# A change to a kernel

A Trainium2 kernel in raw Bass. Each change is traced through the code before it is run; then its result is given, and at the end why.

## The inputs

From the reference program:

~~~python
kernel_name = 'mk_flamingo_gated_d1_seqx_r4_c8a348'
~~~

The reference program's inputs, by name, type and shape:

~~~text
x: float32 [4, 512, 256]
ctx_1024: float32 [4, 512, 256]
g_xattn: float32 [1]
g_ffn: float32 [1]
L0_xattn_wq: float32 [1024, 256]
L0_xattn_wk: float32 [1024, 256]
L0_xattn_wv: float32 [1024, 256]
L0_xattn_wo: float32 [256, 1024]
L0_ffn_shared_up: float32 [2, 128, 256]
L0_ffn_shared_down: float32 [2, 256, 128]
L0_ffn_routed_up: float32 [16, 128, 256]
L0_ffn_routed_down: float32 [16, 256, 128]
L0_ffn_router_w: float32 [16, 256]
~~~

## The kernel

This version passes the check below. Parts that the changes do not touch are left out, as marked.

~~~python
from contextlib import ExitStack
import numpy as np
from concourse import mybir
F32 = mybir.dt.float32
F32R = mybir.dt.float32r
ALU = mybir.AluOpType
ACT = mybir.ActivationFunctionType
AX_X = mybir.AxisListType.X
P = 128
B, L, D = 4, 512, 256
H, DH, W = 16, 64, 64
QUAD = 32
ROPE_BASE = 10000.0
KC = D // P
TT = L // P
G = 4
GD = G * DH
GROUPS = H // G
UNITS = B * GROUPS
CHUNKS = UNITS * G
NS, NR, TOPK = 2, 16, 4
NE = NS + NR
SENT = 8 - TOPK
EPS = 1e-5
SCALE = float(DH) ** -0.5
MASKED = -1e30
PIECE = KC * D
WPIECES = 4 * GROUPS
RAW = 4
WARM_UP = 3
BUFS = 4
ORDER = [("k", 0), ("v", 0), ("q", 0), ("k", 1), ("q", 1), ("v", 1), ("q", 2), ("k", 2), ("v", 2), ("y", 0),
         ("q", 3), ("k", 3), ("v", 3), ("y", 1), ("y", 2), ("y", 3)]
PIECE_OF = {name: i for i, name in enumerate(ORDER)}
LO_ON_V = (0, 1, 2, 4, 6, 7, 8, 10, 12, 14, 16, 18, 20)
OPENED = 5
CLOSING = 61
WEIGHT_STEPS = {5: 9, 6: 10, 7: 11, 8: 12, 9: 13, 11: 14, 13: 15, 41: 16, 45: 17, 49: 18, 51: 19, 53: 20, 55: 21}
PRELOADED = 4
def products(stationary, moving):
    (sh, sl), (mh, ml) = stationary, moving
    return ((sh, mh), (sh, ml), (sl, mh))
def build(nc, x_d, ctx_d, gx_d, gf_d, w_d, e_d, rw_d, cos_d, sin_d, mask_d, ident_d, out_d):
    with ExitStack() as ctx:
        def sb(name, shape, dt=F32):
            return ctx.enter_context(nc.sbuf_tensor(name, shape, dt))
        def sem(name):
            return ctx.enter_context(nc.semaphore(name))
        x = sb("x", [P, B, TT, D])
        wh = sb("wh", [P, NE, PIECE], F32R)
        wl = sb("wl", [P, NE, PIECE], F32R)
        raw = sb("raw", [P, RAW, PIECE])
        xTh = [sb(f"xTh{i}", [P, KC, L], F32R) for i in range(2)]
        xTl = [sb(f"xTl{i}", [P, KC, L], F32R) for i in range(2)]
        craw = sb("craw", [P, KC, L])
        cos = sb("cos", [P, L])
        sin = sb("sin", [P, L])
        mask = sb("mask", [P, 2, P])
        ident = sb("ident", [P, P])
        xn = sb("xn", [P, TT, D])
        stats = sb("stats", [P, TT, 6])
# ... lines 62 to 104 left out
        gT_d = nc.dram_tensor("gate_scratch", (B, NR, L), F32).ap()
        ring = [ctx.enter_context(nc.psum_tensor(f"ring{i}", [P, 2, L], F32)) for i in range(2)]
        psS = [ctx.enter_context(nc.psum_tensor(f"psS{i}", [P, TT, P], F32)) for i in range(2)]
        psT = ctx.enter_context(nc.psum_tensor("psT", [P, TT, P], F32))
        psO = ctx.enter_context(nc.psum_tensor("psO", [P, L], F32))
        in_x = [sem(f"in_x{b}") for b in range(B)]
        in_x0 = [sem(f"in_x0_{half}") for half in range(2)]
        in_ctx = sem("in_ctx")
        in_ctx0 = [sem(f"in_ctx0_{kc}") for kc in range(KC)]
        in_raw = [sem(f"in_raw{i}") for i in range(RAW)]
        in_ident, in_rope = sem("in_ident"), sem("in_rope")
        in_const = sem("in_const")
        idle_set = sem("idle_set")
# ... lines 118 to 143 left out
        up_pe, f_gelu, f_mul = sem("up_pe"), sem("f_gelu"), sem("f_mul")
        f_hi, f_lo, down_pe = sem("f_hi"), sem("f_lo"), sem("down_pe")
        z_out, out_done = sem("z_out"), sem("out_done")
        def slot(i):
            return i if i < NE else i - NE
        def expert_piece(e):
            return WPIECES + e
# ... lines 151 to 180 left out
        transposed = {2 * p + 3: 2 * p for p in range(CHUNKS // 2)}
        experts = [(b, e) for b in range(B) for e in range(NE)]
        N = len(experts)
        after = {n: [] for n in range(N + 2)}
        for e in range(NS + PRELOADED, NE):
            after[e - PRELOADED].append(("w", expert_piece(e)))
        for b in range(B - 1):
            for e, kind in ((4, "stat"), (6, "norm_a"), (7, "norm_b"), (9, "xT"), (10, "r"), (11, "rexp"),
                            (12, "pick_a"), (13, "pick_b"), (15, "gT")):
                in_part = kind in ("stat", "norm_a", "norm_b", "xT")
                after[b * NE + e].append((kind, b + 1 + (B if in_part else 0)))
            after[b * NE + 15] += [("spread", 4 * (b + 1) + quarter) for quarter in range(4)]
        for b in range(B):
            after[b * NE + NE + 1].append(("z", b))
        in_ring = ("xT", "q", "k", "v", "y", "r", "gT")
        opening = [("k", 0), ("v", 0), ("q", 0), ("k", 1), ("q", 1), ("v", 1), ("q", 2)]
# ... lines 197 to 201 left out
        def banks(job):
            if job in ring_at:
                r = ring[ring_at[job] % 2]
                return [r[:, 0, :], r[:, 1, :]]
            if job == ("gT", 0):
                return [psS[0][:, :, :].rearrange("p t c -> p (t c)")]
            return [psT[:, :, :].rearrange("p t c -> p (t c)"),
                    psO[:, :]]
        def both_banks(job):
            return ring[ring_at[job] % 2]
        def rotated(kind, u, pair=1):
            if kind == "k":
                return 2 * u + pair + 1
            return pair + 1 if u == 0 else u + 2
        def joined(kind, u, pair=1):
            return 2 * u + pair + 1 if kind == "k" or u < 2 else u + 3
        def rotations(kind, u):
            if kind == "k" or u == 0:
                return [(rotated(kind, u, pair), slice(pair, pair + 1)) for pair in range(2)]
            return [(rotated(kind, u), slice(0, 2))]
        def released(job):
            kind, n = job
            return {"xT": (xT_lo, n + 1), "q": (qk_mul[0], rotated("q", n)), "k": (qk_mul[1], rotated("k", n)),
                    "v": (v_out, n + 1), "y": (y_out, n + 1),
                    "r": (r_sub, n + 1), "gT": (gT_out, n + 1)}[kind]
        def fillings(u):
            return u // 2 + 1
        def side(j):
            return 0 if j < B else (j - B) % 2
        def wait_w_lo(eng, i):
            on_v = sum(n <= i for n in LO_ON_V)
            if i in LO_ON_V:
                eng.wait_ge(w_lo_v, on_v)
            else:
                eng.wait_ge(w_lo_p, i + 1 - on_v)
        def wait_slot_free(eng, i):
            if i >= NE:
                kind, g = ORDER[slot(i)]
                eng.wait_ge(y_pe if kind == "y" else v_pe, (B - 1) * GROUPS + g + 1)
        def gated_parts(n):
            if n < NS:
                return xTh[1][:, n, :], xTl[1][:, n, :]
            return oTh[:, n % 2, :], oTl[:, n % 2, :]
        def sums(b, half):
            if b % 2:
                return ring[1][:, half, :]
            return psS[half][:, :, :].rearrange("p t c -> p (t c)")
        consts = 16 * 4
        block = ctx.enter_context(nc.Block())
        @block.sync
        def _(sp):
            def load_piece(i):
                if i >= RAW:
                    sp.wait_ge(w_hi, i - RAW + 1)
                    wait_w_lo(sp, i - RAW)
                src = w_d[i] if i < WPIECES else e_d[i - WPIECES]
                sp.dma_start(raw[:, i % RAW, :], src).then_inc(in_raw[i % RAW], 16)
            def load_ctx(b):
                sp.wait_ge(c_lo, b + 1)
                sp.dma_start(craw[:, :, :], ctx_d[b]).then_inc(in_ctx, 16)
            def shift_values(u):
                sp.wait_ge(v_out, u + 1)
                sp.dma_start(v_sh[W:P, u % 2, :, :], v_al[0:W, u % 2, :, :]).then_inc(v_in[u % 2], 16)
                sp.dma_start(v_sh[0:W, u % 2, 1:TT, :],
                             v_al[W:P, u % 2, 0:TT - 1, :]).then_inc(v_in[u % 2], 16)
            def spread_gates(n):
                b, quarter = divmod(n, 4)
                if quarter == 0:
                    sp.wait_ge(gT_out, b + 1)
                    sp.dma_start(gT_d[b], gT).then_inc(gT_dram, 16)
                    sp.wait_ge(gT_dram, 16 * (b + 1))
                for r in range(quarter * NR // 4, (quarter + 1) * NR // 4):
                    if b:
                        sp.wait_ge(f_mul, (b - 1) * NR + r + 1)
                    elif r == 0:
                        sp.wait_ge(qk_rot[0], joined("q", UNITS - 1))
                        sp.wait_ge(qk_rot[1], joined("k", UNITS - 1))
                    elif r == 4:
                        sp.wait_ge(s_pe, CHUNKS)
                        sp.wait_ge(s_exp, CHUNKS)
                    sp.dma_start(gate_bc[:, r, :],
                                 gT_d[b, r].partition_broadcast(P)).then_inc(gate_in[r], 16)
            load_piece(0)
            for kc in range(KC):
                sp.dma_start(craw[:, kc, :], ctx_d[0][:, kc, :]).then_inc(in_ctx0[kc], 16)
            for half in range(2):
                part = slice(2 * half, 2 * half + 2)
                sp.dma_start(x[:, 0, part, :], x_d[0][:, part, :]).then_inc(in_x0[half], 16)
            load_piece(1)
            sp.dma_start(ident[:, :], ident_d).then_inc(in_ident, 16)
            load_piece(2)
            sp.dma_start(cos[:, :], cos_d).then_inc(in_rope, 16)
            sp.dma_start(sin[:, :], sin_d).then_inc(in_rope, 16)
            load_piece(3)
            for dst, src in ((mask[:, :, :], mask_d), (rw[:, :, :], rw_d),
                             (gates_in[:, 0:1], gx_d.partition_broadcast(P)),
                             (gates_in[:, 1:2], gf_d.partition_broadcast(P))):
                sp.dma_start(dst, src).then_inc(in_const, 16)
            def store(b):
                for t in range(TT):
                    sp.wait_ge(z_out, TT * b + t + 1)
                    sp.dma_start(out_d[b][:, t, :], x[:, b, t, :]).then_inc(out_done, 16)
            def do(job):
                kind, n = job
                if kind == "w" and n + RAW < WPIECES + NE:
                    load_piece(n + RAW)
                elif kind == "q" and n % GROUPS == 0 and n // GROUPS + 1 < B:
                    b = n // GROUPS + 1
                    sp.dma_start(x[:, b, :, :], x_d[b]).then_inc(in_x[b], 16)
                    load_ctx(b)
                elif kind == "v":
                    shift_values(n)
                elif kind == "spread":
                    spread_gates(n)
                elif kind == "z":
                    store(n)
            for job in [("w", 0), ("w", 1), ("w", 2), ("w", 3), ("v", 0), ("w", 4), ("w", 5), ("w", 6),
                        ("q", 0), ("v", 1), ("w", 7), ("w", 8)]:
                do(job)
            for c, jobs in steps:
                for job in jobs:
                    do(job)
            for quarter in range(4):
                do(("spread", quarter))
            for n in range(2, N + 2):
                for job in after[n]:
                    do(job)
            sp.wait_ge(out_done, 16 * TT * B)
        @block.gpsimd
        def _(pool):
            links = [0]
            def link(ins):
                links[0] += 1
                ins.then_inc(pool_link, 1)
                pool.wait_ge(pool_link, links[0])
            pool.memset(idle[:, :], 0.0).then_inc(idle_set, 1)
            pool.memset(kT[:, :, :, 0:W], 0.0)
            pool.memset(v_sh[0:W, :, 0, :], 0.0)
            pool.memset(pr[:, :, NR:], -1.0)
            pool.memset(mhalf[:, :], -0.5).then_inc(pool_init, 1)
            pool.wait_ge(pool_init, 1)
            def rotate_q(n):
                part = swap[:, 0, :, :]
                pool.wait_ge(qk_swap[0], rotated("q", n))
                link(pool.tensor_tensor(part, part, sin[:, :].unsqueeze(1).to_broadcast(part.shape),
                                        ALU.mult))
                pool.wait_ge(qk_mul[0], rotated("q", n))
                pool.tensor_tensor(qT[:, n % 2, :, :], qT[:, n % 2, :, :], part,
                                   ALU.add).then_inc(qk_rot[0], 1)
            def rotate_pair(i, n, pair):
                part = swap[:, i, pair, :]
                dst = (qT, kT)[i][:, n % 2, pair, W * i:W * i + L]
                pool.wait_ge(qk_swap[i], rotated("qk"[i], n, pair))
                link(pool.tensor_tensor(part, part, sin[:, :], ALU.mult))
                pool.wait_ge(qk_mul[i], rotated("qk"[i], n, pair))
                pool.tensor_tensor(dst, dst, part, ALU.add).then_inc(qk_rot[i], 1)
            def divide(c):
                pool.wait_ge(s_inv, c + 1)
                pool.tensor_tensor(prob[:, c % BUFS, :, :], prob[:, c % BUFS, :, :],
                                   rinv[:, c % BUFS, :].unsqueeze(2).to_broadcast([P, TT, P]),
                                   ALU.mult).then_inc(s_norm, 1)
            def do(job):
                kind, n = job
                if kind == "w" and n not in LO_ON_V:
                    pool.wait_ge(w_hi, n + 1)
                    pool.tensor_tensor(wl[:, slot(n), :], raw[:, n % RAW, :],
                                       wh[:, slot(n), :].bitcast(F32),
                                       ALU.subtract).then_inc(w_lo_p, 1)
                elif kind == "ctx":
                    pool.wait_ge(c_hi, n + 2)
                    pool.tensor_tensor(xTl[1][:, :, :], craw[:, :, :], xTh[1][:, :, :].bitcast(F32),
                                       ALU.subtract).then_inc(c_lo, 1)
                elif kind == "stat":
                    pool.wait_ge(ln_stat, n + 1)
                    if n:
                        pool.wait_ge(ln_norm, n)
                    power = pool.tensor_tensor(rstd[:, :], vare[:, :], mhalf[:, :], ALU.pow)
                    if n == 0:
                        power.then_inc(ln_rstd, 1)
                        return
                    link(power)
                    pool.tensor_tensor(shift[:, :], nmean[:, :], rstd[:, :], ALU.mult).then_inc(ln_rstd, 1)
            do(("stat", 0))
            pool.wait_ge(ln_norm, 1)
            do(("w", 3))
            pool.wait_ge(in_rope, 32)
            rotate_pair(1, 0, 0)
            rotate_pair(1, 0, 1)
            rotate_pair(0, 0, 0)
            rotate_pair(0, 0, 1)
            do(("w", 5))
            divide(0)
            rotate_pair(1, 1, 0)
            divide(1)
            rotate_pair(0, 1, 0)
            rotate_pair(0, 1, 1)
            divide(2)
            rotate_pair(1, 1, 1)
            divide(3)
            for c, jobs in steps:
                u, k = divmod(c, G)
                if k == 1 and u + 1 < UNITS:
                    rotate_q(u + 1)
                if k == 2 and u + 1 < UNITS:
                    rotate_pair(1, u + 1, 0)
                divide(c - 1)
                if k == 2 and u + 1 < UNITS:
                    rotate_pair(1, u + 1, 1)
                for job in jobs:
                    do(job)
            for c in range(CLOSING - 1, CHUNKS):
                divide(c)
            for n in range(2, N + 2):
                for job in after[n]:
                    do(job)
        @block.scalar
        def _(act):
            def round_bank_pair(dst, job, ready, done):
                act.wait_ge(ready, job[1] + 1)
                two = banks(job)
                if job in ring_at:
                    act.activation(dst[:, :, :], both_banks(job)[:, :, :], ACT.Copy).then_inc(done, 1)
                else:
                    act.activation(dst[:, 0, :], two[0], ACT.Copy)
                    act.activation(dst[:, 1, :], two[1], ACT.Copy).then_inc(done, 1)
            def gelu(n):
                act.wait_ge(up_pe, n + 1)
                if n >= 2:
                    act.wait_ge(f_lo, n - 1)
                act.activation(act_g[:, n % 2, :], ring[0][:, n % 2, :],
                               ACT.Gelu).then_inc(f_gelu, 1)
            def round_gated(n):
                b, e = experts[n]
                if e < NS:
                    act.wait_ge(f_gelu, n + 1)
                else:
                    act.wait_ge(f_mul, b * NR + e - NS + 1)
                if n < NS:
                    act.wait_ge(v_pe, UNITS)
                elif n < NS + 2:
                    act.wait_ge(y_pe, UNITS)
                else:
                    act.wait_ge(down_pe, 2 * (n - 1))
                src = act_g if e < NS else act_f
                act.activation(gated_parts(n)[0], src[:, n % 2, :], ACT.Copy).then_inc(f_hi, 1)
            def expert(n):
                if 1 <= n <= N:
                    round_gated(n - 1)
                if n < N:
                    gelu(n)
            def do(job):
                kind, n = job
                if kind == "w":
                    act.wait_ge(in_raw[n % RAW], 16 * (n // RAW + 1))
                    wait_slot_free(act, n)
                    act.activation(wh[:, slot(n), :], raw[:, n % RAW, :], ACT.Copy).then_inc(w_hi, 1)
                elif kind == "ctx" and n == 0:
                    for kc in range(KC):
                        act.wait_ge(in_ctx0[kc], 16)
                        act.activation(xTh[1][:, kc, :], craw[:, kc, :], ACT.Copy).then_inc(c_hi, 1)
                elif kind == "ctx":
                    act.wait_ge(in_ctx, 16 * n)
                    act.wait_ge(v_pe, GROUPS * n)
                    act.activation(xTh[1][:, :, :], craw[:, :, :], ACT.Copy).then_inc(c_hi, 1)
                elif kind == "xT":
                    round_bank_pair(xTh[side(n)], job, xT_pe, xT_hi)
                elif kind == "v":
                    act.wait_ge(v_pe, n + 1)
                    if n >= 2:
                        act.wait_ge(oT_pe, 2 * (n - 1))
                        act.wait_ge(v_in[n % 2], 32 * (fillings(n) - 1))
                    act.activation(v_al[:, n % 2, :, :].rearrange("p t d -> p (t d)"),
                                   both_banks(job)[:, :, :].rearrange("p a n -> p (a n)"),
                                   ACT.Copy).then_inc(v_out, 1)
                elif kind == "expert":
                    expert(n)
                elif kind == "rexp":
                    act.wait_ge(r_sub, n + 1)
                    act.activation(lexp[:, :, :], lex[:, :, :], ACT.Exp).then_inc(r_exp, 1)
                elif kind in ("norm_a", "norm_b"):
                    normalise(n, kind)
            def normalise(j, kind):
                act.wait_ge(ln_rstd, j + 1)
                act.wait_ge(xT_pe, j)
                for t in range(TT // 2) if kind == "norm_a" else range(TT // 2, TT):
                    last = act.activation(xn[:, t, :], x[:, j % B, t, :], ACT.Identity,
                                          bias=shift[:, t:t + 1], scale=rstd[:, t:t + 1])
                if kind == "norm_b":
                    last.then_inc(ln_norm, 1)
            def softmax_numerator(c):
                act.wait_ge(s_max, c + 1)
                if c >= BUFS:
                    act.wait_ge(p_pe, c - BUFS + 1)
                for t in range(TT):
                    last = act.activation(prob[:, c % BUFS, t, :], sneg[c % BUFS][:, t, :], ACT.Exp,
                                          bias=nmax[:, c % 4, t:t + 1], scale=-1.0,
                                          accum_out=rsum[:, c % 4, t:t + 1])
                last.then_inc(s_exp, 1)
            def copy_transposed(c):
                act.wait_ge(p_pe, c + 1)
                if c >= 4:
                    act.wait_ge(oT_pe, c // 2 - 1)
                act.activation(pT[:, c % 4, :, :], psT[:, :, :], ACT.Copy).then_inc(p_out, 1)
            def round_att(p):
                act.wait_ge(oT_pe, p + 1)
                if p >= 2:
                    act.wait_ge(y_pe, p // 2)
                act.activation(oTh[:, p % 2, :], psO[:, :], ACT.Copy).then_inc(oT_hi, 1)
            for job in (("w", 0), ("ctx", 0), ("w", 1), ("w", 2), ("w", 3), ("xT", 0), ("w", 4), ("w", 5),
                        ("v", 0), ("w", 6)):
                do(job)
            act.wait_ge(in_const, consts)
            act.activation(tg[:, :], gates_in[:, :], ACT.Tanh).then_inc(tg_done, 1)
            act.activation(rw_parts[:, :, 0, :], rw[:, :, :], ACT.Copy).then_inc(rw_hi, 1)
            softmax_numerator(0)
            softmax_numerator(1)
            do(("w", 7))
            do(("v", 1))
            copy_transposed(0)
            copy_transposed(1)
            softmax_numerator(2)
            softmax_numerator(3)
            do(("w", 8))
            round_att(0)
            softmax_numerator(4)
            for c, jobs in steps:
                if c in transposed:
                    copy_transposed(transposed[c])
                if c in attended:
                    round_att(attended[c])
                softmax_numerator(c)
                if c in transposed:
                    copy_transposed(transposed[c] + 1)
                for job in jobs:
                    do(job)
            copy_transposed(58)
            softmax_numerator(61)
            copy_transposed(59)
            do(("rexp", 0))
            round_att(29)
            softmax_numerator(62)
            copy_transposed(60)
            softmax_numerator(63)
            copy_transposed(61)
            expert(0)
            round_att(30)
            copy_transposed(62)
            expert(1)
            copy_transposed(63)
            expert(2)
            for job in after[2]:
                do(job)
            round_att(31)
            expert(3)
            for job in after[3]:
                do(job)
            for n in range(4, N + 2):
                expert(n)
                for job in after[n]:
                    do(job)
        @block.vector
        def _(dve):
            links = [0]
            def link(ins):
                links[0] += 1
                ins.then_inc(dve_link, 1)
                dve.wait_ge(dve_link, links[0])
            def rest_bank_pair(dst, hi, job, hi_done, done):
                dve.wait_ge(hi_done, job[1] + 1)
                two = banks(job)
                if job in ring_at:
                    dve.tensor_tensor(dst[:, :, :], both_banks(job)[:, :, :], hi[:, :, :].bitcast(F32),
                                      ALU.subtract).then_inc(done, 1)
                else:
                    dve.tensor_tensor(dst[:, 0, :], two[0], hi[:, 0, :].bitcast(F32), ALU.subtract)
                    dve.tensor_tensor(dst[:, 1, :], two[1], hi[:, 1, :].bitcast(F32),
                                      ALU.subtract).then_inc(done, 1)
            def statistics(j):
# ... lines 580 to 584 left out
                for t in range(TT):
                    if j == 0 and t % 2 == 0:
                        dve.wait_ge(in_x0[t // 2], 16)
                    last = dve.bn_stats(stats[:, t, :], x[:, b, t, :])
                link(last)
# ... lines 590 to 595 left out
            def normalise_first():
                dve.wait_ge(ln_rstd, 1)
                for t in range(TT):
                    last = dve.tensor_scalar(xn[:, t, :], x[:, 0, t, :], mv[:, t, 0:1],
                                             rstd[:, t:t + 1], ALU.subtract, ALU.mult)
                last.then_inc(ln_norm, 1)
            def rotate(job, pair=None):
                kind, u = job
                i = "qk".index(kind)
                if u == 0:
                    dve.wait_ge(in_rope, 32)
                else:
                    dve.wait_ge(qk_rot[i], joined(kind, u - 1))
# ... lines 609 to 611 left out
                for done, pairs in rotations(kind, u):
                    if pair is not None and pair != pairs.start:
                        continue
                    part = both_banks(job)[:, pairs, :]
                    dve.wait_ge(qk_pe[i], rotated("q", u, pairs.start) if u == 0 else u + 2)
                    dve.stream_shuffle(swap[:, i, pairs, :], part,
                                       [(lane + QUAD // 2) % QUAD for lane in range(QUAD)]
                                       ).then_inc(qk_swap[i], 1)
                    dve.tensor_tensor(dst[:, pairs, :], part,
                                      cos[:, :].unsqueeze(1).to_broadcast(part.shape),
                                      ALU.mult).then_inc(qk_mul[i], 1)
            def router(b):
                job = ("r", b)
                by_parts = banks(job)[0][:, 0:2 * TT * NR].rearrange("p (t a e) -> p t a e", t=TT, a=2)
                dve.wait_ge(r_pe, b + 1)
                link(dve.tensor_copy(lex[:, :, :], by_parts[:, :, 0, :]))
                link(dve.tensor_tensor(lex[:, :, :], lex[:, :, :], by_parts[:, :, 1, :], ALU.add))
                link(dve.tensor_reduce(lmax[:, :], lex[:, :, :], AX_X, ALU.max))
                dve.tensor_tensor(lex[:, :, :], lex[:, :, :],
                                  lmax[:, :].unsqueeze(2).to_broadcast([P, TT, NR]),
                                  ALU.subtract).then_inc(r_sub, 1)
            def pick_a(b):
                dve.wait_ge(r_exp, b + 1)
                link(dve.tensor_reduce(lsum[:, :], lexp[:, :, :], AX_X, ALU.add))
                link(dve.reciprocal(linv[:, :], lsum[:, :]))
                if b == 0:
                    dve.wait_ge(pool_init, 1)
                link(dve.tensor_tensor(pr[:, :, 0:NR], lexp[:, :, :],
                                       linv[:, :].unsqueeze(2).to_broadcast([P, TT, NR]), ALU.mult))
                for t in range(TT):
                    last = dve.max(top[:, t, :], pr[:, t, 0:NR])
                link(last)
            def pick_b(b):
                link(dve.memset(top[:, :, TOPK:8], -1.0))
                for t in range(TT):
                    last = dve.match_replace(rep[:, t, :], top[:, t, :], pr[:, t, :], -2.0)
                link(last)
                if b:
                    dve.wait_ge(gT_pe, b)
                dve.scalar_tensor_tensor(gate[:, :, :], rep[:, :, 0:NR], -1.5, pr[:, :, 0:NR],
                                         ALU.is_lt, ALU.mult).then_inc(r_gate, 1)
            def gated(n):
                b, e = experts[n]
                r = e - NS
                dve.wait_ge(f_gelu, n + 1)
                dve.wait_ge(gate_in[r], 16 * (b + 1))
                if b == 0 and r == 0:
                    dve.wait_ge(p_pe, CHUNKS)
                dve.wait_ge(f_hi, n - 1)
                dve.tensor_tensor(act_f[:, n % 2, :], act_g[:, n % 2, :], gate_bc[:, r, :],
                                  ALU.mult).then_inc(f_mul, 1)
            def rest_gated(n):
                b, e = experts[n]
                dve.wait_ge(f_hi, n + 1)
                hi, lo = gated_parts(n)
                src = act_g if e < NS else act_f
                dve.tensor_tensor(lo, src[:, n % 2, :], hi.bitcast(F32),
                                  ALU.subtract).then_inc(f_lo, 1)
            def expert(n):
                if 1 <= n <= N:
                    rest_gated(n - 1)
                if n < N and experts[n][1] >= NS:
                    gated(n)
            def do(job):
                kind, n = job
                if kind == "w" and n in LO_ON_V:
                    dve.wait_ge(w_hi, n + 1)
                    dve.tensor_tensor(wl[:, slot(n), :], raw[:, n % RAW, :],
                                      wh[:, slot(n), :].bitcast(F32), ALU.subtract
                                      ).then_inc(w_lo_v, 1)
                elif kind == "ctx" and n == 0:
                    for kc in range(KC):
                        dve.wait_ge(c_hi, kc + 1)
                        dve.tensor_tensor(xTl[1][:, kc, :], craw[:, kc, :], xTh[1][:, kc, :].bitcast(F32),
                                          ALU.subtract).then_inc(c_lo, 1)
                elif kind == "stat":
                    statistics(n)
                elif (kind, n) == ("norm", 0):
                    normalise_first()
                elif kind == "xT":
                    rest_bank_pair(xTl[side(n)], xTh[side(n)], job, xT_hi, xT_lo)
                elif kind in "qk":
                    rotate(job)
                elif kind == "y":
                    b = n // GROUPS
                    dve.wait_ge(y_pe, n + 1)
                    if n:
                        dve.wait_ge(y_out, n)
                    else:
                        dve.wait_ge(tg_done, 1)
                    dve.scalar_tensor_tensor(x[:, b, :, :].rearrange("p t d -> p (t d)"),
                                             both_banks(job)[:, :, :].rearrange("p a n -> p (a n)"),
                                             tg[:, 0:1], x[:, b, :, :].rearrange("p t d -> p (t d)"),
                                             ALU.mult, ALU.add).then_inc(y_out, 1)
                elif kind == "r":
                    router(n)
                elif kind == "pick_a":
                    pick_a(n)
                elif kind == "pick_b":
                    pick_b(n)
                elif kind == "gT":
                    dve.wait_ge(gT_pe, n + 1)
                    if n:
                        dve.wait_ge(gT_dram, 16 * n)
                    dve.tensor_copy(gT, banks(job)[0][0:NR, :]).then_inc(gT_out, 1)
                elif kind == "expert":
                    expert(n)
                elif kind == "z":
                    for t in range(TT):
                        dve.wait_ge(down_pe, 2 * NE * (n + 1) - 1 + t // 2)
                        dve.scalar_tensor_tensor(x[:, n, t, :], sums(n, t // 2)[:, t % 2 * D:t % 2 * D + D],
                                                 tg[:, 1:2], x[:, n, t, :],
                                                 ALU.mult, ALU.add).then_inc(z_out, 1)
            def score_max(c):
                dve.wait_ge(s_pe, c + 1)
                if c == 0:
                    dve.wait_ge(in_const, consts)
                if c >= BUFS:
                    dve.wait_ge(s_exp, c - BUFS + 1)
                for t in range(TT):
                    last = dve.tensor_tensor_reduce(sneg[c % BUFS][:, t, :], psS[c % 2][:, t, :],
                                                    mask[:, min(t, 1), :], -SCALE, -MASKED * 1e3,
                                                    ALU.add, ALU.min, nmax[:, c % 4, t:t + 1])
                last.then_inc(s_max, 1)
            def invert(c):
                dve.wait_ge(s_exp, c + 1)
                if c >= BUFS:
                    dve.wait_ge(s_norm, c - BUFS + 1)
                dve.reciprocal(rinv[:, c % BUFS, :], rsum[:, c % BUFS, :]).then_inc(s_inv, 1)
            def rest_att(p):
                dve.wait_ge(oT_hi, p + 1)
                dve.tensor_tensor(oTl[:, p % 2, :], psO[:, :], oTh[:, p % 2, :].bitcast(F32),
                                  ALU.subtract).then_inc(oT_lo, 1)
            for job in (("w", 0), ("ctx", 0), ("stat", 0), ("w", 1), ("w", 2), ("norm", 0)):
                do(job)
            rotate(("k", 0), 0)
            do(("xT", 0))
            rotate(("k", 0), 1)
            do(("w", 4))
            rotate(("q", 0))
            rotate(("k", 1), 0)
            score_max(0)
            score_max(1)
            rotate(("k", 1), 1)
            invert(0)
            rotate(("q", 1))
            invert(1)
            do(("w", 6))
            score_max(2)
            score_max(3)
            invert(2)
            do(("w", 7))
            invert(3)
            rest_att(0)
            score_max(4)
            score_max(5)
            rotate(("q", 2))
            do(("w", 8))
            for c, jobs in steps:
                if c == G + 3:
                    dve.wait_ge(rw_hi, 1)
                    dve.tensor_tensor(rw_parts[:, :, 1, :], rw[:, :, :],
                                      rw_parts[:, :, 0, :].bitcast(F32), ALU.subtract).then_inc(rw_lo, 1)
                if c % 2 == 0:
                    score_max(c)
                    score_max(c + 1)
                invert(c - 1)
                if c in attended:
                    rest_att(attended[c])
                for job in jobs:
                    do(job)
            invert(60)
            router(0)
            score_max(62)
            score_max(63)
            invert(61)
# ... lines 788 to 810 left out
        def _(pe):
            def product(out, stationary, moving, start=True, stop=True, check=False):
                n = len(stationary)
                for i, (s, m) in enumerate(zip(stationary, moving)):
                    for j, (a, b) in enumerate(products(s, m)):
                        last = pe.matmul(out, a, b, start=start and i == 0 and j == 0,
                                         stop=stop and i == n - 1 and j == 2,
                                         skip_group_check=check)
                return last
            def weights(i):
                pe.wait_ge(w_hi, i + 1)
                wait_w_lo(pe, i)
            def cols(i, a, n):
                return wh[:, slot(i), a:a + n], wl[:, slot(i), a:a + n]
            def keep_warm(count):
                bank = psS[0][:, :, :].rearrange("p t c -> p (t c)")
                for _ in range(count):
                    pe.matmul(bank, idle[:, 0:P], idle[:, :],
                              start=True, stop=True)
            def claim(job):
                if job == last_y:
                    pe.wait_ge(*released(ring_jobs[-1]))
                elif job in ring_at:
                    at = ring_jobs.index(job)
                    if at >= 2:
                        pe.wait_ge(*released(ring_jobs[at - 2]))
                elif job[0] == "xT" and job[1]:
                    pe.wait_ge(p_out, CHUNKS)
                    pe.wait_ge(oT_lo, CHUNKS // 2)
                    if job[1] > B + 1:
                        pe.wait_ge(gT_out, job[1] - B)
                elif job[0] == "r":
                    pe.wait_ge(xT_lo, B + job[1] + 1)
                elif job == ("gT", 0):
                    pe.wait_ge(s_max, CHUNKS)
                elif job[0] == "gT":
                    pe.wait_ge(r_sub, job[1] + 1)
            def up(n):
                b, e = experts[n]
                i = expert_piece(e)
                if b == 0:
                    weights(i)
                if n < 2:
                    pe.wait_ge(*released(("r", 0)))
                else:
                    pe.wait_ge(f_gelu, n - 1)
                if e == 0:
                    pe.wait_ge(xT_lo, B + b + 1)
                X = side(B + b)
                product(ring[0][:, n % 2, :], [cols(i, kc * P, P) for kc in range(KC)],
                        [(xTh[X][:, kc, :], xTl[X][:, kc, :]) for kc in range(KC)]
                        ).then_inc(up_pe, 1)
            def down(n):
                b, e = experts[n]
                i = expert_piece(e)
                pe.wait_ge(f_lo, n + 1)
                if e == 0:
                    if b >= 2:
                        pe.wait_ge(z_out, TT * (b - 1))
                    elif b:
                        pe.wait_ge(*released(last_y))
                    else:
                        pe.wait_ge(s_max, CHUNKS)
                        pe.wait_ge(gT_out, 1)
                hi, lo = gated_parts(n)
                for t in range(TT):
                    half, at = t // 2, (t % 2) * D
                    last = product(sums(b, half)[:, at:at + D],
                                   [(hi[:, t * P:(t + 1) * P], lo[:, t * P:(t + 1) * P])],
                                   [cols(i, D, D)], start=(e == 0 and t % 2 == 0), stop=(e == NE - 1),
                                   check=True)
                    if t % 2:
                        last.then_inc(down_pe, 1)
            def expert(n):
                if n < N - 1:
                    up(n)
                if n == N - 2:
                    up(n + 1)
                if n >= 4:
                    down(n - 2)
            def do(job):
                kind, n = job
                if kind not in in_ring:
                    return
                claim(job)
                two = banks(job)
                if kind == "xT":
                    if n == 0:
                        pe.wait_ge(in_ident, 16)
                    pe.wait_ge(ln_norm, n + 1)
                    for kc in range(KC):
                        for t in range(TT):
                            last = pe.transpose(two[kc][:, t * P:(t + 1) * P],
                                                xn[:, t, kc * P:(kc + 1) * P], ident[:, :])
                    last.then_inc(xT_pe, 1)
                elif kind in "qk":
                    b, g = divmod(n, GROUPS)
                    i = PIECE_OF[kind, g]
                    weights(i)
                    if kind == "q":
                        pe.wait_ge(xT_lo, b + 1)
                    elif n:
                        pe.wait_ge(c_lo, b + 2)
                    X = 0 if kind == "q" else 1
                    for half in range(2):
                        for kc in range(KC):
                            if (kind, n, half) == ("k", 0, 0):
                                pe.wait_ge(c_lo, kc + 1)
                            last = product(two[half], [cols(i, kc * D + half * P, P)],
                                           [(xTh[X][:, kc, :], xTl[X][:, kc, :])],
                                           start=kc == 0, stop=kc == KC - 1)
                        if n == 0 or half:
                            last.then_inc(qk_pe["qk".index(kind)], 1)
                elif kind == "v":
                    b, g = divmod(n, GROUPS)
                    i = PIECE_OF["v", g]
                    weights(i)
                    pe.wait_ge(c_lo, b + 2)
                    for t in range(TT):
                        last = product(two[t // 2][:, (t % 2) * GD:(t % 2 + 1) * GD],
                                       [(xTh[1][:, kc, t * P:(t + 1) * P],
                                         xTl[1][:, kc, t * P:(t + 1) * P]) for kc in range(KC)],
                                       [cols(i, kc * D, D) for kc in range(KC)])
                    last.then_inc(v_pe, 1)
                elif kind == "y":
                    i = PIECE_OF["y", n % GROUPS]
                    weights(i)
                    pe.wait_ge(oT_lo, 2 * (n + 1))
                    for t in range(TT):
                        last = product(two[t // 2][:, (t % 2) * D:(t % 2 + 1) * D],
                                       [(oTh[:, j, t * P:(t + 1) * P], oTl[:, j, t * P:(t + 1) * P])
                                        for j in range(2)],
                                       [cols(i, j * D, D) for j in range(2)])
                    last.then_inc(y_pe, 1)
                elif kind == "r":
                    pe.wait_ge(rw_lo, 1)
                    pe.wait_ge(xT_lo, B + n + 1)
                    X = side(B + n)
                    for t in range(TT):
                        for kc in range(KC):
                            for part in (xTh[X], xTl[X]):
                                last = pe.matmul(two[0][:, t * 2 * NR:(t + 1) * 2 * NR],
                                                 part[:, kc, t * P:(t + 1) * P],
                                                 rw_parts[:, kc, :, :].rearrange("p a e -> p (a e)"),
                                                 start=kc == 0 and part is xTh[X],
                                                 stop=kc == KC - 1 and part is xTl[X])
                    last.then_inc(r_pe, 1)
                elif kind == "gT":
                    pe.wait_ge(r_gate, n + 1)
                    for t in range(TT):
                        last = pe.transpose(two[0][0:NR, t * P:(t + 1) * P], gate[:, t, :], ident[:, :])
                    last.then_inc(gT_pe, 1)
            def scores(c):
# ... lines 964 to 968 left out
                for blk in range(L // W):
                    t, e = divmod(blk, 2)
                    for odd in range(2):
                        rows = slice(odd * DH, odd * DH + DH)
                        last = pe.matmul(psS[odd][e * W:(e + 1) * W, t, :],
                                         qT[rows, u % 2, h // 2, blk * W:(blk + 1) * W],
# ... lines 975 to 978 left out
            def transpose_probs(c):
                pe.wait_ge(s_norm, c + 1)
                if c:
                    pe.wait_ge(p_out, c)
                for t in range(TT):
                    last = pe.transpose(psT[:, t, :], prob[:, c % BUFS, t, :], ident[:, :])
                last.then_inc(p_pe, 1)
            def values(p):
# ... lines 987 to 1057 left out
_OUT = ((B, L, D), "float32")
def tables():
# ... lines 1060 to 1062 left out
    ang = ang[:, row % DH // QUAD * (QUAD // 2) + row % (QUAD // 2)].T
    cos = np.ascontiguousarray(np.cos(ang).astype(np.float32))
    sin = np.sin(ang).astype(np.float32) * np.where(row % QUAD < QUAD // 2, -1, 1).astype(np.float32)[:, None]
    r = np.arange(P)[:, None] % W
    c = np.arange(P)[None, :]
    seen = np.where(c < W, c >= r, c - W <= r)
    first = seen & ~((np.arange(P)[:, None] < W) & (c < W))
    mask = np.stack([np.where(m, 0.0, MASKED) for m in (first, seen)], 1).astype(np.float32)
    return cos, np.ascontiguousarray(sin), mask, np.eye(P, dtype=np.float32)
def kernel(x, ctx_1024, g_xattn, g_ffn, L0_xattn_wq, L0_xattn_wk, L0_xattn_wv, L0_xattn_wo,
           L0_ffn_shared_up, L0_ffn_shared_down, L0_ffn_routed_up, L0_ffn_routed_down,
# ... lines 1074 to 1076 left out
    def a(v):
        return np.asarray(v)
# ... lines 1079 to 1086 left out
    w = np.stack([by_kind[kind][g] for kind, g in ORDER])
    up = np.concatenate([a(L0_ffn_shared_up), a(L0_ffn_routed_up)]).reshape(NE, P, KC, P)
    up = up.transpose(0, 3, 2, 1).reshape(NE, P, D)
    down = np.concatenate([a(L0_ffn_shared_down), a(L0_ffn_routed_down)]).transpose(0, 2, 1)
    e = np.concatenate([up, down], 2)
    rw = a(L0_ffn_router_w).reshape(NR, KC, P).transpose(2, 1, 0)
    cos, sin, mask, ident = tables()
    arrays = dict(x=xt, ctx=ct, gx=a(g_xattn), gf=a(g_ffn), w=w, e=e, rw=rw, cos=cos, sin=sin,
                  mask=mask, ident=ident)
    arrays = {f"in_{k}": np.ascontiguousarray(v) for k, v in arrays.items()}
    nc = bacc.Bacc("TRN2", target_bir_lowering=False, num_devices=1)
    args = [nc.dram_tensor(k, v.shape, F32, kind="ExternalInput").ap() for k, v in arrays.items()]
    args.append(nc.dram_tensor("out", (B, P, TT, D), F32, kind="ExternalOutput").ap())
# ... lines 1100 to 1103 left out
~~~

## The check

Each version is built for the chip and then run in the instruction-level simulator with its race detector on. The run must end, and the outputs must be finite and agree with the reference within bounds. A version can fail by a data race, a semaphore race, a deadlock, NaN or inf, wrong values, a read of memory that it has not written, or a refusal by the build. The simulator fills memory that was never written with NaN and refuses most reads of bytes that still belong to an earlier tile. The race detector takes semaphore waits and drains, with what follows from them, as order. Queue order serves between TensorE's matmuls and transposes, except in the row-tile case below; on another engine it does not order a compute instruction's write after an earlier compute instruction's read, whatever the distance. It also counts as data races, when nothing orders them, two engines on one PSUM bank and 32-partition quadrant, reads included; two matmuls from different row tiles of one tiling mode into one bank and quadrant; and two Pool instructions in which different Q7 cores both read or both write the same 16 partitions, the cores being counted from each operand's start partition. A wait on an engine's compute instruction covers its earlier compute instructions. Most reads of SBUF or PSUM bytes last written under another tensor's name are refused, padding included.

## Change 1, to the kernel above

~~~diff
--- before.py
+++ after.py
@@ -284,14 +284,8 @@
             load_piece(0)
             for kc in range(KC):
                 sp.dma_start(craw[:, kc, :], ctx_d[0][:, kc, :]).then_inc(in_ctx0[kc], 16)
-            for half in range(2):
-                part = slice(2 * half, 2 * half + 2)
-                sp.dma_start(x[:, 0, part, :], x_d[0][:, part, :]).then_inc(in_x0[half], 16)
             load_piece(1)
-            sp.dma_start(ident[:, :], ident_d).then_inc(in_ident, 16)
             load_piece(2)
-            sp.dma_start(cos[:, :], cos_d).then_inc(in_rope, 16)
-            sp.dma_start(sin[:, :], sin_d).then_inc(in_rope, 16)
             load_piece(3)
             for dst, src in ((mask[:, :, :], mask_d), (rw[:, :, :], rw_d),
                              (gates_in[:, 0:1], gx_d.partition_broadcast(P)),
@@ -441,7 +435,7 @@
                 elif n < NS + 2:
                     act.wait_ge(y_pe, UNITS)
                 else:
-                    act.wait_ge(down_pe, 2 * (n - 1))
+                    act.wait_ge(down_pe, TT * (n - 1))
                 src = act_g if e < NS else act_f
                 act.activation(gated_parts(n)[0], src[:, n % 2, :], ACT.Copy).then_inc(f_hi, 1)
             def expert(n):
@@ -507,6 +501,12 @@
                 if p >= 2:
                     act.wait_ge(y_pe, p // 2)
                 act.activation(oTh[:, p % 2, :], psO[:, :], ACT.Copy).then_inc(oT_hi, 1)
+            for half in range(2):
+                part = slice(2 * half, 2 * half + 2)
+                act.dma_start(x[:, 0, part, :], x_d[0][:, part, :]).then_inc(in_x0[half], 16)
+            act.dma_start(ident[:, :], ident_d).then_inc(in_ident, 16)
+            act.dma_start(cos[:, :], cos_d).then_inc(in_rope, 16)
+            act.dma_start(sin[:, :], sin_d).then_inc(in_rope, 16)
             for job in (("w", 0), ("ctx", 0), ("w", 1), ("w", 2), ("w", 3), ("xT", 0), ("w", 4), ("w", 5),
                         ("v", 0), ("w", 6)):
                 do(job)
@@ -718,7 +718,7 @@
                     expert(n)
                 elif kind == "z":
                     for t in range(TT):
-                        dve.wait_ge(down_pe, 2 * NE * (n + 1) - 1 + t // 2)
+                        dve.wait_ge(down_pe, TT * (NE * (n + 1) - 1) + t // 2 * 2 + 2)
                         dve.scalar_tensor_tensor(x[:, n, t, :], sums(n, t // 2)[:, t % 2 * D:t % 2 * D + D],
                                                  tg[:, 1:2], x[:, n, t, :],
                                                  ALU.mult, ALU.add).then_inc(z_out, 1)
@@ -879,8 +879,7 @@
                                    [(hi[:, t * P:(t + 1) * P], lo[:, t * P:(t + 1) * P])],
                                    [cols(i, D, D)], start=(e == 0 and t % 2 == 0), stop=(e == NE - 1),
                                    check=True)
-                    if t % 2:
-                        last.then_inc(down_pe, 1)
+                    last.then_inc(down_pe, 1)
             def expert(n):
                 if n < N - 1:
                     up(n)
~~~

### Trace

1. The hunks in order.
   - Sync block: the loads of `x[:, 0, part, :]` (in_x0[0], in_x0[1]), `ident` (in_ident), `cos` and `sin` (in_rope) leave the SP queue.
   - `round_gated`: the wait for n >= 4 becomes `act.wait_ge(down_pe, TT * (n - 1))`.
   - Scalar block: the same five DMAs now stand before the first `do(job)` on ACT, with the same semaphores.
   - Vector `z`: the wait becomes `down_pe >= TT * (NE * (n + 1) - 1) + t // 2 * 2 + 2`.
   - PE `down`: `last.then_inc(down_pe, 1)` now fires for each of the four t instead of t = 1 and 3.

2. Are the five loads legal from ACT? All are plain fp32 to fp32 copies, DRAM to SBUF, with no cast, accumulate or transpose. The Trainium skill's DMA page lists plain DMAs as HWDGE work, issued from SP or ACT. The destinations are `[P, 2, 256]` parts of x, `[P, P]` and `[P, L]`, unchanged from the SP form. ACT and SP are the two HWDGE issuers. Legal.

3. What waits stood with the removed lines on SP? In the before version, `load_piece(0)` through `load_piece(3)` have i < RAW = 4, so none waits, and neither did the craw, x, ident, cos or sin loads. No wait leaves with the block. Does a later SP instruction rely on those loads by queue order? `sp.dma_start(x[:, b, :, :], x_d[b])` uses b >= 1, which is disjoint from x[:, 0]. `load_ctx` writes craw after c_lo. `store(0)` reads x[:, 0, t, :] after z_out >= t + 1. That z instruction is on DVE, which waited in_x0[0] and in_x0[1] in the statistics loop at j == 0. The chain is load, in_x0, DVE, z_out, store.

4. Does anything write those destinations before the load, so that the new queue leaves a write-after-write open? x[:, 0] is otherwise written by `y` and `z` on DVE. Both come after statistics(0), whose printed lines wait `in_x0[t // 2]` at 16 for t = 0 and t = 2. No printed line writes ident, cos or sin otherwise. Pool's starting memsets touch idle, kT, v_sh, pr and mhalf.

5. Readers of each moved load.
   - x[:, 0]: the `bn_stats` at t = 0, 1 follow in_x0[0] >= 16, and those at t = 2, 3 follow in_x0[1] >= 16. `normalise_first` is later on the same DVE queue, past the same waits. ACT's `normalise` for j = B = 4 (b = 0) waits ln_rstd >= 5, which descends from DVE statistics after y's writes.
   - ident: the first PE use is xT 0, behind `pe.wait_ge(in_ident, 16)`. transpose_probs and gT come later on PE.
   - cos: DVE `rotate` at u == 0 waits in_rope >= 32. Two DMAs each add 16 to that semaphore, and 32 is reached only when both have landed, so a mixed partial count cannot satisfy it.
   - sin: Pool waits in_rope >= 32 before `rotate_pair(1, 0, 0)`.
   A semaphore race on in_rope would need a threshold below 32 somewhere; the printed waits all use 32.

6. Could ACT block? The five issues carry no wait, and ACT next runs ("w", 0), waiting in_raw[0] >= 16 from SP's first DMA, itself unblocked. ACT's own semaphore waits come after the issues, so no load sits behind a wait that needs it. For example, ("xT", 0) on ACT needs xT_pe, then ln_norm, then in_x0, all issued earlier. No cycle arises.

7. Now the down_pe count. One `down(n)` has TT = 4 trips. Old increments fell at t = 1 and 3, making 2 per expert; new ones fall at t = 0, 1, 2, 3, making 4 per expert. N = 4 * 18 = 72, so the final count goes from 144 to 288. Is 288 too large for the counter? The passing kernel already waits `out_done` at 16 * 4 * 4 = 256, so no 8-bit ceiling applies. The Trainium skill does not state a maximum value. Nothing printed suggests one near 288.

8. `round_gated(n)` overwrites oTh[:, n % 2], last read by down(n - 2). It needs downs 0 to n - 2, which is n - 1 experts.
   - n = 4: threshold 12, downs 0, 1, 2 complete at 3 * 4 = 12. Exact.
   - n = 40: threshold 156 = 39 * 4. Exact, down(38) finished.
   - n = 71: threshold 280 = 70 * 4, down(69) finished.
   Does it deadlock? ACT runs round_gated(n) in expert(n + 1), and PE runs down(n - 2) in expert(n), before down(n) needs f_lo from it. For n = 4, down(2) needs f_lo >= 3, from round_gated(2), which waited only y_pe. The order is acyclic. n = 2 and 3 use y_pe, and n = 0 and 1 use v_pe, untouched.

9. `z` on DVE. The last expert of batch n is number NE * (n + 1) - 1, and before it 4 * (NE * (n + 1) - 1) increments have fired.
   - n = 0: base 4 * 17 = 68. t = 0, 1 wait 70: t = 0 and 1 of down(17) done, so half 0's bank is complete. t = 2, 3 wait 72: all done, half 1 complete.
   - n = 2: base 4 * 53 = 212, waits 214 and 216.
   - n = 3: base 4 * 71 = 284, waits 286 and 288, and 288 is the final total, so it is reachable.
   Old waits for n = 0 were 35 and 36, that is, the same two completion points.

10. Is there a bank conflict from reading at 70 while PE writes? sums(0, 0) is psS[0] and sums(0, 1) is psS[1], each [P, 4, 128] fp32 = 2048 bytes, one bank. At 70 PE may be writing psS[1] at t = 2, 3, while DVE reads psS[0]. For odd b the halves are ring[1][:, 0, :] and ring[1][:, 1, :], again distinct banks. Waiting for t = 1 even when reading t = 0 columns matters, since both share the bank; `t // 2 * 2 + 2` gives 2 rather than 1 for t = 0, so PE has left that bank.

11. Do the next batch's downs overwrite before z? For b = 1 ring[1] is used after `released(last_y)`. For b = 2, `pe.wait_ge(z_out, TT * (b - 1))` waits 4, all of z(0). z_out is not altered.

12. Is the added increment at even t sound? `last` is the third matmul of the product, an engine instruction, and matmuls complete in program order, so the count stays monotone with completion. All increments come from PE alone, through this one site in the printed code.

13. Is any down_pe waiter left with the old scale? In the printed code only round_gated and z wait on it. `claim`, `up`, `released`, SP's spread (f_mul) and store (z_out) use others. The omitted tails of the vector and PE blocks, and the hidden start of statistics, cannot be checked and are not guessed at.

14. Weighing. No missing edge, no unreachable threshold and no operand rule broken was found. The riskiest new access is z's read of psS[0] while PE is still inside down(17), closed by the threshold 70 = 4 * 17 + 2. The next is round_gated's overwrite of oTh, closed by `TT * (n - 1)`. The forecast is that the version passes.

Verdict before the run: it passes the check (chance of passing: 93 in 100).

### Result

The version passed the check. It also gave the right result on a Trainium2 chip.

## Why change 1 passed

A near version failed with a data race:

~~~text
PsumBankConflict: PSUM bank conflict (core 0): DVE READ(psS0) and the earlier PE WRITE(psS0) both use PSUM bank 4, partitions 0-31, and nothing orders them: the earlier instruction is PE instruction #2854 and engine DVE is only synchronized with PE instructions through #2851.
Prior Instruction I-7329 :  PE Matmult out=[dt.float32@psS0_set+256:[[512, 128], [1, 256]]] in=[dt.float32r@wh_set+7936:[[9216, 128], [1, 256]], dt.float32r@oTl_set+640:[[1024, 128], [1, 128]]] start_tensor_calc=False stop_tensor_calc=True tile_size=(128, 128) tile_position=(0, 0)  update:S[down_pe]++1
[cut]
~~~

From that version to this one:

~~~diff
--- before.py
+++ after.py
@@ -719,5 +719,5 @@
                 elif kind == "z":
                     for t in range(TT):
-                        dve.wait_ge(down_pe, TT * (NE * (n + 1) - 1) + t + 1)
+                        dve.wait_ge(down_pe, TT * (NE * (n + 1) - 1) + t // 2 * 2 + 2)
                         dve.scalar_tensor_tensor(x[:, n, t, :], sums(n, t // 2)[:, t % 2 * D:t % 2 * D + D],
                                                  tg[:, 1:2], x[:, n, t, :],
~~~

The weakest point is `z`, which reads a PSUM bank that PE has just filled. `down` now increments `down_pe` after each of its four products, so one bank gets two increments: `half, at = t // 2, (t % 2) * D` puts t = 0 and t = 1 into the same bank. For even batches `sums` returns `psS[0]` or `psS[1]`. The wait `TT * (NE * (n + 1) - 1) + t // 2 * 2 + 2` rounds up to the end of the bank: for n = 0 it is 70, 70, 72, 72. This is the same point that 35 and 36 marked under the old count.

The near version waited `+ t + 1`, so its first read came at 69, after only the t = 0 product. Its message names a `psS0` read on DVE against the PE write at `psS0_set+256`, which is the t = 1 product. PE #2854 is three matmuls past #2851, exactly one product. The columns differ, but the bank and quadrant are the same.

The checker's rule, with which the Trainium skill's PSUM page agrees, forbids two engines on one bank and quadrant, disjoint columns included.

`round_gated` is rescaled to match: `TT * (n - 1)` still covers n - 1 whole experts.

The trace in hindsight. The forecast was right. Steps 9 and 10 decided it: 70 and 72 mark whole banks, and step 10 says why t = 0 must wait for 2 and not 1, the near version's fault. One step is false. Step 8 says round_gated(2) "waited only y_pe"; expert 2 is routed, so it also waits `f_mul` >= 1, which DVE's `gated(2)` supplies, and no cycle follows. The total of 288 rests on `down(0)` and `down(1)`, whose calls are not printed. The pass settles in the simulator, and the chip run on the chip, the open doubts over a count of 288, the five loads issued from ACT and the left-out lines.

To carry over. When a semaphore on PSUM writes is made finer, recompute every wait on it and round each reader's threshold up to the last write into that bank and quadrant that nothing orders after the read, not to the last write of the columns read.
